# A change to a kernel

A Trainium2 kernel in raw Bass. Each change is traced through the code before it is run; then its result is given, and at the end why.

## The inputs

From the reference program:

~~~python
kernel_name = 'mk_macaron_d1_jaxref_r4_55c593'
_drawn_inputs = setup_inputs
def setup_inputs(seed: int=0):
    np.random.seed(seed)
    _w = jnp.asarray
    def _L0_attn_setup():
        import jax, jax.numpy as jnp
        import numpy as np
        B, L, D = (4, 512, 512)
        E, N, DT, DC = (1024, 16, 128, 4)
        EPS = 1e-05
        key = jax.random.key(seed)
        ks = jax.random.split(key, 12)
        s = lambda k, shape, scale: jax.random.normal(k, shape, jnp.float32) * scale
        return {'x': jax.random.normal(ks[0], (B, L, D), jnp.float32), 'norm_w': jnp.ones((D,), jnp.float32), 'W_skip': s(ks[1], (E, D), 0.02), 'W_in': s(ks[2], (E, D), 0.02), 'conv_w': s(ks[3], (E, 1, DC), 0.1), 'conv_b': jnp.zeros((E,), jnp.float32), 'Wd1': s(ks[4], (DT, E), 0.02), 'Wd2': s(ks[5], (E, DT), 0.02), 'bd2': jnp.zeros((E,), jnp.float32), 'WB': s(ks[6], (N, E), 0.02), 'WC': s(ks[7], (N, E), 0.02), 'A_log': s(ks[8], (E, N), 0.5), 'W_D': jnp.ones((E,), jnp.float32), 'W_out': s(ks[9], (D, E), 0.02)}
    _L0_attn_in = _L0_attn_setup()
    def _L0_ffn_setup():
        import jax, jax.numpy as jnp
        import numpy as np
        def _sparsify_2to4(h):
            B, S, I = h.shape
            g = h.reshape(B, S, I // 4, 4)
            a = jnp.abs(g)
            _, idx = jax.lax.top_k(a, 2)
            pos = jnp.arange(4)
            mask = (pos == idx[..., 0:1]) | (pos == idx[..., 1:2])
            return (g * mask.astype(g.dtype)).reshape(B, S, I)
        key = jax.random.key(seed)
        k1, k2, k3, k4 = jax.random.split(key, 4)
        B, S, H, I = (4, 512, 512, 2048)
        x = jax.random.normal(k1, (B, S, H), dtype=jnp.float32)
        w_gate = jax.random.normal(k2, (H, I), dtype=jnp.float32) / np.sqrt(H)
        w_up = jax.random.normal(k3, (H, I), dtype=jnp.float32) / np.sqrt(H)
        w_down = jax.random.normal(k4, (I, H), dtype=jnp.float32) / np.sqrt(I)
        return {'x': x, 'w_gate': w_gate, 'w_up': w_up, 'w_down': w_down}
    _L0_ffn_in = _L0_ffn_setup()
    _d = {'L0_attn_x': _L0_attn_in['x'], 'L0_attn_norm_w': _L0_attn_in['norm_w'], 'L0_attn_W_skip': _L0_attn_in['W_skip'], 'L0_attn_W_in': _L0_attn_in['W_in'], 'L0_attn_conv_w': _L0_attn_in['conv_w'], 'L0_attn_conv_b': _L0_attn_in['conv_b'], 'L0_attn_Wd1': _L0_attn_in['Wd1'], 'L0_attn_Wd2': _L0_attn_in['Wd2'], 'L0_attn_bd2': _L0_attn_in['bd2'], 'L0_attn_WB': _L0_attn_in['WB'], 'L0_attn_WC': _L0_attn_in['WC'], 'L0_attn_A_log': _L0_attn_in['A_log'], 'L0_attn_W_D': _L0_attn_in['W_D'], 'L0_attn_W_out': _L0_attn_in['W_out'], 'L0_ffn_w_gate': _L0_ffn_in['w_gate'], 'L0_ffn_w_up': _L0_ffn_in['w_up'], 'L0_ffn_w_down': _L0_ffn_in['w_down']}
    _x0 = _d['L0_attn_x']
    _d['L0_attn_x'] = jax.random.normal(jax.random.fold_in(jax.random.key(seed), 1), (8, 512, 512), dtype=_x0.dtype)
    del _x0
    return _d
def setup_inputs(seed=0):
    import zlib
    import numpy as np
    out = dict(_drawn_inputs(seed))
    spreads = {'L0_attn_norm_w': (1.0, 0.2),
     'L0_attn_conv_b': (0.0, 0.1),
     'L0_attn_bd2': (0.0, 0.1),
     'L0_attn_W_D': (1.0, 0.2)}
    factors = {}
    for name, (base, spread) in spreads.items():
        noise = np.random.default_rng([zlib.crc32(name.encode()), seed]).standard_normal(out[name].shape)
        drawn = base * np.exp(spread * noise) if base else spread * noise
        out[name] = jnp.asarray(drawn.astype(out[name].dtype))
    for name, factor in factors.items():
        out[name] = (out[name] * factor).astype(out[name].dtype)
    return out
~~~

## The kernel

This version passes the check below. Parts that the changes do not touch are left out, as marked.

~~~python
import numpy as np
import concourse.bass as bass
from concourse import mybir
from contextlib import ExitStack
B, L, D = 8, 512, 512
E, N, DT, DC = 1024, 16, 128, 4
I = 2048
P = 128
KD = D // P
KE = E // P
QUADS = I // (4 * P)
UNITS = N * KE
STEP = 2 * QUADS
RING = 3
SLOTS = 4
RAWS = 8
AHEAD = SLOTS - 1
EPS = 1e-05
C_NORM = 0
# ... lines 20 to 23 left out
C_WD = C_AL + KE * N
# ... lines 25 to 28 left out
START_JOBS = 2 + KE
# ... lines 30 to 32 left out
ADD_LAST = (15, 17, 18, 19)
# ... lines 34 to 42 stand in the diff
        self.reg = None
        self.start = None
        self.per = {}
    def count(self, name):
        return self.n.get(name, 0)
    def add(self, name, k=1):
        self.n[name] = self.count(name) + k
    def enter(self, reg, per):
        self.reg, self.per, self.start = reg, per, dict(self.n)
# ... lines 52 to 57 left out
    def at(self, name, value=None):
        value = self.count(name) if value is None else value
        if self.reg is None or not self.per.get(name):
            return max(value, 0)
        return self.reg * self.per[name] + value
class Body:
    def __init__(self, b, ffn1, ffn2, scan, project, norm_next, reg=None, steps=8):
        self.b, self.reg = b, reg
        self.kinds = ([("G" if ffn1 else None)] * 4 + [("F" if ffn2 else None)] * 4)[8 - steps:]
        self.scan, self.project, self.norm_next = scan, project, norm_next
        self.split = b == -1
        self.ticks = steps * STEP
        self.units = STEP * sum(k is not None for k in self.kinds)
        self.first_step = next((s for s, k in enumerate(self.kinds) if k), None)
        self.side = []
        self.at_tick = []
        for tick in range(self.ticks):
            s, q = divmod(tick, STEP)
            new = []
            if ffn2 and steps == 8 and tick in (NORM_F, NORM_F + 2):
# ... lines 78 to 98 stand in the diff
        return next(tick for tick, units in enumerate(self.units_at) if u in units)
    def row(self, offset):
        return self.b + offset if self.reg is None else self.reg + (self.b + offset)
def per_body():
    full = Body(1, True, True, True, True, True)
    per = {"product_ready": full.units + KD + START_JOBS, "side_ready": len(full.side)}
    banks = [BANK_DT, BANK_BC] + BANK_OUT + BANK_DL
    for k in range(4):
# ... lines 107 to 113 stand in the diff
    for name in ("conv_ready", "u_ready", "gated_ready"):
        per[name] = KE
# ... lines 116 to 130 stand in the diff
    f32, r32, bf16 = mybir.dt.float32, mybir.dt.float32r, mybir.dt.bfloat16
# ... lines 132 to 134 left out
    with ctx:
        def sb(name, shape, dt=f32):
            return ctx.enter_context(nc.sbuf_tensor(name, shape, dt))
# ... lines 138 to 140 left out
        x1_dram = nc.dram_tensor("x1_dram", [B, P, KD, L], f32).ap()
# ... lines 142 to 160 stand in the diff
        y = sb("y", [P, KE, L])
        delta = sb("delta", [P, KE, L])
        du = sb("du", [P, KE, L])
        Bb = [sb(f"Bb{k}", [P, L]) for k in range(2)]
        Cb = [sb(f"Cb{k}", [P, L]) for k in range(2)]
# ... lines 166 to 172 stand in the diff
        skb = [sq[:, k, :] for k in range(2)]
# ... lines 174 to 188 stand in the diff
            prologue()
# ... lines 190 to 206 left out
        def _(sp):
# ... lines 208 to 211 left out
            def load_raw(n):
                s, q = divmod(n, STEP)
                sp.dma_start(raw[n % RAWS], ffn_w[s, q // 2, q % 2]).then_inc(sem[f"raw_loaded_{n % RAWS}"], 16)
            def store_split(n):
# ... lines 216 to 221 stand in the diff
            def store_out(body):
                for k in range(2):
                    sp.wait_ge(sem[f"side_read_{k}"], w.at(f"side_read_{k}"))
                sp.dma_start(row_of(out, body, -1), F[:]).then_inc(sem["res_f_free"], 16)
                w.add("res_f_free", 16)
            def load_mam(k, src):
# ... lines 228 to 246 stand in the diff
                for tick in range(body.ticks):
# ... lines 248 to 253 stand in the diff
                                sp.wait_ge(sem["split_ready"], tick - 1)
# ... lines 255 to 257 left out
                    elif body.kinds[s]:
                        n = tick - STEP * body.first_step
# ... lines 260 to 269 stand in the diff
                    if body.project:
                        e, odd = divmod(tick - PROJECT + 2, 2)
                        if not odd and 0 <= e < KE:
                            if e < 2:
                                sp.wait_ge(sem["product_ready"], w.at("product_ready", g0))
                            else:
                                sp.wait_ge(sem["side_ready"], w.at("side_ready", s0 + body.index(("skip", e - 2)) + 1))
                            load_mam(e % 2, mam_w[e])
                        if tick == NORM_M + 2:
# ... lines 279 to 298 stand in the diff
                    k = body.index(("skip", e))
                    sp.wait_ge(sem[f"side_read_{k % 2}"], w.at(f"side_read_{k % 2}", uses[k % 2] + k // 2 + 1))
                    sp.dma_start(row_of(skip_dram, body, 1)[:, e, :], skb[e % 2]).then_inc(sem[f"skip_stored_{e % 2}"], 16)
                    w.add(f"skip_stored_{e % 2}", 16)
                e, odd = divmod(tick - PROJECT - 5, 2)
                if not odd and 0 <= e < KE:
# ... lines 305 to 311 stand in the diff
                done = w.count("product_ready")
                if body.scan:
                    if body.project:
                        sp.wait_ge(sem["side_ready"], w.at("side_ready", s0 + body.index(("skip", KE - 1)) + 1))
# ... lines 316 to 330 left out
                    sp.wait_ge(sem["bank_read_1"], w.at("bank_read_1", w.count("bank_read_1") + 2))
                    sp.dma_start(bc_dram, bcs).then_inc(sem["bc_stored"], 16)
# ... lines 333 to 335 left out
                    sp.wait_ge(sem["bc_stored"], w.at("bc_stored"))
# ... lines 337 to 342 left out
                for c in range(CHUNKS):
# ... lines 344 to 348 left out
                    if body.project:
                        if c == 0:
                            for k in range(2):
                                sp.wait_ge(sem[f"u_stored_{k}"], w.at(f"u_stored_{k}"))
                            if body.split:
                                sp.wait_ge(sem["split_ready"], body.units)
# ... lines 355 to 372 stand in the diff
            def head():
# ... lines 374 to 382 left out
            sp.wait_ge(sem["res_f_free"], w.at("res_f_free"))
            sp.wait_ge(sem["x1_stored"], w.at("x1_stored"))
# ... lines 385 to 388 left out
            sp.wait_ge(sem["bc_stored"], w.at("bc_stored"))
        @block.tensor
        def _(pe):
# ... lines 392 to 406 left out
            def side_product(pairs):
                bank = side_bank()
                for k, (lhsT, rhs) in enumerate(pairs):
                    mm = nc.tensor.matmul(bank[:], lhsT, rhs, start=(k == 0), stop=(k == len(pairs) - 1))
                mm.then_inc(sem["side_ready"], 1)
            def variance():
# ... lines 413 to 415 left out
                    pe.wait_ge(sem["squares_ready"], w.at("squares_ready"))
# ... lines 417 to 419 left out
                        mm.then_inc(sem["squares_read"], 1)
                mm.then_inc(sem["side_ready"], 1)
            def mean(x):
                side_product([(ones[:], x[:, k, :]) for k in range(KD)])
# ... lines 424 to 430 stand in the diff
                            pe.wait_ge(sem[f"side_read_{k}"], w.at(f"side_read_{k}"))
# ... lines 432 to 447 stand in the diff
                    if part == 0:
                        weights(f"mam_loaded_{e % 2}")
                        if e == 0:
                            pe.wait_ge(sem["normed_ready"], w.at("normed_ready"))
                    side_product([(wmam[e % 2][:, part + k, :], zm[:, k, :]) for k in range(KD)])
            out_read = {}
            def run(body, prev):
                for bank in range(4):
                    out_read[bank] = w.count(f"bank_read_{bank}")
                for tick in range(body.ticks):
                    s, q = divmod(tick, STEP)
                    if body.kinds[s]:
# ... lines 460 to 463 left out
                            pe.wait_ge(sem["normed_ready"], w.at("normed_ready"))
# ... lines 465 to 468 left out
                        hi, lo = wunit[q % SLOTS][:, 0], wunit[q % SLOTS][:, 1]
                        product(2 * (j % 2) + up_side, [(part[:, k, :], x[:, k, :]) for k in range(KD)
                                                        for part, x in ((hi, zhi), (hi, zlo), (lo, zhi))])
# ... lines 472 to 478 stand in the diff
                    w.add(f"bank_read_{BANK_DT}")
# ... lines 480 to 494 left out
                    pe.wait_ge(sem["x_loaded"], w.at("x_loaded"))
# ... lines 496 to 528 left out
                pe.wait_ge(sem["const_ready"], 1)
                w.add("x_loaded", 16)
                pe.wait_ge(sem["x_loaded"], w.at("x_loaded"))
# ... lines 532 to 538 left out
        def _(act):
            w = Walk()
            def squares(src, mean_at, half):
                if half == 0:
                    k = mean_at % 2
                    act.wait_ge(sem["normed_ready"], w.at("normed_ready"))
                    act.wait_ge(sem[f"side_read_{k}"], w.at(f"side_read_{k}", mean_at // 2 + 1))
                else:
                    w.add("squares_read")
                    act.wait_ge(sem["squares_read"], w.at("squares_read"))
                nc.scalar.activation(sq[:], src[:, 2 * half:2 * half + 2, :], ACT.Square).then_inc(sem["squares_ready"], 1)
            def root(var_at):
# ... lines 551 to 562 stand in the diff
            def split_high(n):
                act.wait_ge(sem[f"raw_loaded_{n % RAWS}"], 16 * (n // RAWS + 1))
                if n >= SLOTS:
# ... lines 566 to 577 stand in the diff
                n, e = divmod(u, KE)
                act.wait_ge(sem["state_ready"], w.at("state_ready", u0 + u - RING + 1))
                nc.scalar.activation(decay[u % RING][:], delta[:, e, :], ACT.Exp, scale=aneg[:, e, n:n + 1]).then_inc(sem["decay_ready"], 1)
            def run(body, prev):
# ... lines 582 to 584 left out
                    act.wait_ge(sem["delta_ready"], w.at("delta_ready"))
# ... lines 586 to 593 stand in the diff
                    act.wait_ge(sem[f"skip_stored_{e % 2}"], w.at(f"skip_stored_{e % 2}", k0 + 16 * (e // 2)))
                    nc.scalar.activation(skb[e % 2], side[k % 2][:], ACT.Silu).then_inc(sem[f"side_read_{k % 2}"], 1)
                def silu_u(e):
                    act.wait_ge(sem["conv_ready"], w.at("conv_ready", c0 + e + 1))
                    nc.scalar.activation(cv[e % 2][:], cv[e % 2][:], ACT.Silu).then_inc(sem["u_ready"], 1)
# ... lines 599 to 622 left out
                for tick in range(body.ticks + 1):
                    s, q = divmod(tick, STEP)
                    done = (s, q // 2 - 1) if q else (s - 1, 3)
                    done = done if q % 2 == 0 and tick and body.kinds[done[0]] else None
# ... lines 627 to 634 stand in the diff
                        project(tick)
# ... lines 636 to 645 left out
                    for u in units[2:]:
# ... lines 647 to 652 stand in the diff
                            act.wait_ge(sem["side_read_0"], w.at("side_read_0", (k + 2) // 2))
                            act.wait_ge(sem["side_read_1"], w.at("side_read_1", (k + 1) // 2))
                        act.wait_ge(sem["x1_stored"], w.at("x1_stored"))
                        act.dma_start(H[:], row_of(x1_dram, body, 0)).then_inc(sem["x1_loaded"], 16)
# ... lines 657 to 672 left out
                if body.scan:
                    act.wait_ge(sem["weighted_ready"], w.at("weighted_ready"))
# ... lines 675 to 680 stand in the diff
                    nc.scalar.activation(dts[:], main[BANK_DT][:], ACT.Copy).then_inc(sem[f"bank_read_{BANK_DT}"], 1)
# ... lines 682 to 703 left out
                act.wait_ge(sem["bc_stored"], w.at("bc_stored"))
# ... lines 705 to 710 left out
                act.wait_ge(sem["side_ready"], w.at("side_ready", w.count("side_ready")))
# ... lines 712 to 757 left out
        def _(dve):
# ... lines 759 to 763 left out
            def centre(k, at, x):
                dve.wait_ge(sem["side_ready"], w.at("side_ready", at + 1))
                nc.vector.tensor_tensor(zm[:], x[:], side[k][:].unsqueeze(1).broadcast_to([P, KD, L]),
                                        ALU.subtract).then_inc(sem[f"side_read_{k}"], 1)
            def add_eps(k, at):
                dve.wait_ge(sem["side_ready"], w.at("side_ready", at + 1))
# ... lines 770 to 778 left out
                nc.vector.tensor_tensor(zlo[:], zm[:], zhi[:], ALU.subtract).then_inc(sem["normed_ready"], 1)
                w.add("normed_ready")
            def split_low(n):
                dve.wait_ge(sem["high_ready"], n + 1)
                nc.vector.tensor_tensor(wunit[n % SLOTS][:, 1], raw[n % RAWS], wunit[n % SLOTS][:, 0],
                                        ALU.subtract).then_inc(sem["split_ready"], 1)
            def rms_eps(k, at):
                dve.wait_ge(sem["side_ready"], w.at("side_ready", at + 1))
# ... lines 787 to 792 left out
                last.then_inc(sem["normed_ready"], 1)
                w.add("normed_ready")
            def pair(s, j):
                gate, up_bank = 2 * (j % 2), 2 * (j % 2) + 1
                w.add("product_ready", 2)
# ... lines 798 to 804 stand in the diff
                w.add("magnitude_ready", 4)
                dve.wait_ge(sem["magnitude_ready"], w.at("magnitude_ready"))
                dve.wait_ge(sem["hidden_ready"], w.at("hidden_ready"))
# ... lines 808 to 812 left out
                    ins.then_inc(sem["quad_compared"], 1)
                    w.add("quad_compared")
                    dve.wait_ge(sem["quad_compared"], w.at("quad_compared"))
# ... lines 816 to 822 left out
            def select(s, members):
# ... lines 824 to 833 stand in the diff
# ... lines 834 to 840 left out
                if (q, part) == (3, 0):
# ... lines 842 to 852 stand in the diff
                dve.wait_ge(sem["side_ready"], w.at("side_ready", k + 1))
                nc.vector.scalar_tensor_tensor(dst[:, t, :], side[k % 2][:], 0.5, src[:, t, :],
                                               ALU.mult, ALU.add).then_inc(sem[f"side_read_{k % 2}"], 1)
            def convolve(body, s0, e, c0, v0):
# ... lines 857 to 863 stand in the diff
                    ins = nc.vector.scalar_tensor_tensor(c[:], x[:, k:k + L], tap(k), c[:], ALU.mult, ALU.add)
                    if k < DC - 1:
                        own(ins)
                ins.then_inc(sem["conv_ready"], 1)
# ... lines 868 to 891 left out
                    dve.wait_ge(sem["x1_loaded"], w.at("x1_loaded"))
# ... lines 893 to 916 left out
            def run(body, prev):
# ... lines 918 to 927 left out
                for tick in range(body.ticks + 1):
# ... lines 929 to 932 left out
                    if tick:
                        for key in body.at_tick[tick - 1]:
                            if key[0] == "down":
# ... lines 936 to 944 stand in the diff
                        mean_at, var_at = norms["F"]
                        if tick == NORM_F + 1:
                            centre(mean_at % 2, mean_at, H)
# ... lines 948 to 970 left out
                    sparse = s and body.kinds[s - 1]
                    if sparse:
# ... lines 973 to 980 stand in the diff
                    times_c(u0, UNITS - 1)
# ... lines 982 to 987 left out
            def tail(body, s0, c0, v0, norms):
# ... lines 989 to 995 stand in the diff
# ... lines 996 to 1013 left out
                if body.project:
# ... lines 1015 to 1018 left out
                    for half in range(2):
# ... lines 1020 to 1027 left out
                            dve.wait_ge(sem["product_ready"], bc_done)
# ... lines 1029 to 1035 stand in the diff
            def head(x):
# ... lines 1037 to 1042 left out
                inverse()
# ... lines 1044 to 1052 stand in the diff
                head(G)
# ... lines 1054 to 1059 left out
        def _(pool):
# ... lines 1061 to 1079 left out
            def run(body, prev):
# ... lines 1081 to 1087 left out
                for u in range(UNITS - RING, UNITS):
                    sum_states(u0, u)
# ... lines 1090 to 1099 stand in the diff
def kernel(L0_attn_x, L0_attn_norm_w, L0_attn_W_skip, L0_attn_W_in, L0_attn_conv_w, L0_attn_conv_b, L0_attn_Wd1,
# ... lines 1101 to 1108 left out
    down = a(L0_ffn_w_down).reshape(QUADS, P, 4, KD, P).transpose(0, 3, 1, 2, 4)
# ... lines 1110 to 1128 left out
~~~

## The check

Each version is built for the chip and then run in the instruction-level simulator with its race detector on. The run must end, and the outputs must be finite and agree with the reference within bounds. A version can fail by a data race, a semaphore race, a deadlock, NaN or inf, wrong values, a read of memory that it has not written, or a refusal by the build. The simulator fills memory that was never written with NaN and refuses most reads of bytes that still belong to an earlier tile. The race detector takes semaphore waits and drains, with what follows from them, as order. Queue order serves between TensorE's matmuls and transposes, except in the row-tile case below; on another engine it does not order a compute instruction's write after an earlier compute instruction's read, whatever the distance. It also counts as data races, when nothing orders them, two engines on one PSUM bank and 32-partition quadrant, reads included; two matmuls from different row tiles of one tiling mode into one bank and quadrant; and two Pool instructions in which different Q7 cores both read or both write the same 16 partitions, the cores being counted from each operand's start partition. A wait on an engine's compute instruction covers its earlier compute instructions. Most reads of SBUF or PSUM bytes last written under another tensor's name are refused, padding included.

## Change 1, to the kernel above

~~~diff
--- before.py
+++ after.py
@@ -34,9 +34,9 @@
 SQUARES_G, ROOT_G = 11, 14
 NORM_F = 3 * STEP
 FINISH_F = 4 * STEP
-NORM_M = 5 * STEP
-LOAD_H = 6 * STEP + 2
-PROJECT = 5 * STEP + 6
+NORM_M = 5 * STEP + 1
+LOAD_H = 6 * STEP + 4
+PROJECT = NORM_M + 6
 class Walk:
     def __init__(self):
         self.n = {}
@@ -78,21 +78,27 @@
                 new.append(("mean" if tick == NORM_F else "var", "F"))
             if project and tick in (NORM_M, NORM_M + 2):
                 new.append(("mean" if tick == NORM_M else "var", "M"))
-            if q >= 4 and s > 0 and self.kinds[s - 1]:
-                new.append(("down", s - 1, q - 4))
+            for ds, t in ((s - 1, q - 5), (s - 2, q + 3)):
+                if 0 <= t < KD and ds >= 0 and self.kinds[ds]:
+                    new.append(("down", ds, t))
             if project and 0 <= tick - PROJECT < 2 * KE:
                 e, skip = divmod(tick - PROJECT, 2)
                 new.append(("skip" if skip else "in", e))
             self.at_tick.append(new)
             self.side += new
-        passes = [(3 * KD if self.kinds[tick // STEP] else 2 * KD) + 4 * KD * len(self.at_tick[tick]) for tick in range(self.ticks)]
+        passes = [(3 * KD if self.kinds[tick // STEP] else 2 * KD) + sum(3 * KD if key[0] == "down" else 4 * KD for key in self.at_tick[tick])
+                  for tick in range(self.ticks)]
         self.lead = LEAD if scan else 0
         ends = [self.lead + (UNITS - LEAD) * sum(passes[:tick + 1]) // sum(passes) if scan else 0 for tick in range(self.ticks)]
         self.units_at = [range(a, b) for a, b in zip([self.lead] + ends, ends)]
+        if self.kinds[-1]:
+            self.side.append(("down", steps - 2, KD - 1))
         if norm_next:
             self.side += [("mean", "G"), ("var", "G")]
         if self.kinds[-1]:
             self.side += [("down", steps - 1, t) for t in range(KD)]
+    def down_tick(self, s, t):
+        return STEP * (s + 1) + 5 + t
     def index(self, key):
         return self.side.index(key)
     def tick_of(self, u):
@@ -107,7 +113,7 @@
         per[f"bank_read_{k}"] = full.units // 4 + banks.count(k)
     for k in range(2):
         per[f"side_read_{k}"] = len(full.side) // 2
-    per.update({"magnitude_ready": 32, "quad_compared": 8, "hidden_ready": 8, "squares_ready": 6, "squares_read": 3,
+    per.update({"magnitude_ready": 32, "quad_compared": 8, "selected_ready": 16, "hidden_high_ready": 16, "hidden_ready": 16, "squares_ready": 6, "squares_read": 3,
                 "root_ready": 3, "normed_ready": 3, "dve_step": 1 + 3 + 2 * 2 + 8 * 2 + KE * (DC - 1), "log_step": 4})
     for name in ("decay_ready", "input_ready", "state_ready", "weighted_ready", "sum_ready"):
         per[name] = UNITS
@@ -116,15 +122,15 @@
     per.update({"log_ready": 2, "delta_ready": 2, "du_ready": 2, "first_term_ready": CHUNKS, "gated_used": CHUNKS - 1})
     for k in range(SLOTS):
         per[f"unit_loaded_{k}"] = 16 * full.units // SLOTS
-    for t in range(KD):
-        per[f"down_loaded_{t}"] = 16 * 8
+    for k in range(2):
+        per[f"down_loaded_{k}"] = 16 * 8 * KD // 2
     for k in range(2):
         per[f"mam_loaded_{k}"] = 16 * ((KE + CHUNKS) // 2 + (k == 0))
         per[f"bc_loaded_{k}"] = 32 * N // 2
         per[f"u_stored_{k}"] = per[f"skip_stored_{k}"] = 16 * KE // 2
     for c in range(CHUNKS):
         per[f"y_loaded_{c}"] = 16
-    per.update({"bc_stored": 16, "x_loaded": 16, "x1_loaded": 16, "x1_stored": 16, "res_f_free": 16,
+    per.update({"bc_stored": 16, "x_loaded": 16, "residual_loaded": 16, "x1_loaded": 16, "x1_stored": 16, "res_f_free": 16,
                 "u_loaded_0": 16, "u_loaded_1": 16, "skip_loaded": 16})
     return per
 def build(nc, x_in, ffn_w, down_w, mam_w, out_w, wdt_in, wbc_in, wd2_in, small_in, out):
@@ -142,19 +148,23 @@
         skip_dram = nc.dram_tensor("skip_dram", [B, P, KE, L], f32).ap()
         u_dram = nc.dram_tensor("u_dram", [P, KE, L], f32).ap()
         hl_dram = nc.dram_tensor("hl_dram", [QUADS, 4, 2, P, 2, KD, P], f32).ap()
+        hl_down_dram = nc.dram_tensor("hl_down_dram", [QUADS, KD, P, 2, 4, P], f32).ap()
         wunit = [sb(f"wunit{k}", [P, 2, KD, P], r32) for k in range(SLOTS)]
-        wdown = [sb(f"wdown{t}", [P, 4, P]) for t in range(KD)]
+        wdown = [sb(f"wdown{k}", [P, 2, 4, P], r32) for k in range(2)]
         wmam = [sb(f"wmam{k}", [P, KE, P]) for k in range(2)]
         wbc = sb("wbc", [P, KE, 2 * N])
         wd2 = sb("wd2", [P, E])
         small = sb("small", [P, SMALL])
         aneg = sb("aneg", [P, KE, N])
         ones = sb("ones", [P, P])
-        G, H, F = (sb(name, [P, KD, L]) for name in ("res_g", "res_h", "res_f"))
+        G, H = (sb(name, [P, KD, L]) for name in ("res_g", "res_h"))
+        F = G
         zhi = sb("zhi", [P, KD, L], r32)
         zlo = sb("zlo", [P, KD, L], r32)
         zm = sb("zm", [P, KD, L])
-        h = [sb(f"h{k}", [P, 4, L]) for k in range(2)]
+        hraw = sb("hraw", [P, 5, L])
+        hhi = sb("hhi", [P, 4, L], r32)
+        hlo = sb("hlo", [P, 4, L], r32)
         ab = sb("ab", [P, 4, L])
         cmp = sb("cmp", [P, 6, L], bf16)
         wins = sb("wins", [P, 4, L], bf16)
@@ -166,7 +176,7 @@
         db = [sb(f"db{k}", [P, L]) for k in range(RING)]
         hs = [sb(f"hs{k}", [P, L]) for k in range(2)]
         pr = [sb(f"pr{k}", [P, L]) for k in range(RING)]
-        up = [sb(f"up{k}", [P, DC - 1 + L]) for k in range(2)]
+        up = sb("up", [P, DC - 1 + L])
         cv = [sb(f"cv{k}", [P, L]) for k in range(2)]
         sq = sb("sq", [P, 2, L])
         rt, rs = sq[:, 0, :], sq[:, 1, :]
@@ -174,15 +184,19 @@
         raw = [y[:, k, :].rearrange("p (k m) -> p k m", k=KD) for k in range(RAWS)]
         bcs = pr[0][0:2 * N, :]
         dts = hs[0]
-        soft = h[0]
+        soft = hraw[:, 0:4, :]
+        raw_down = [delta[:, k, :].rearrange("p (j d) -> p j d", j=4) for k in range(4)]
         main = [pb(f"main{k}") for k in range(4)]
         side = [pb(f"side{k}") for k in range(2)]
         decay = [pb("decay0"), pb("decay1"), sb("decay2", [P, L])]
         sem = {name: ctx.enter_context(nc.semaphore(name)) for name in
                ["params_loaded", "const_ready", "aneg_ready", "high_ready", "split_ready", *PER,
-                *(f"raw_loaded_{k}" for k in range(RAWS)), *(f"split_stored_{k}" for k in range(SLOTS))]}
+                "down_high_ready", "down_split_ready", *(f"raw_down_loaded_{k}" for k in range(4)),
+                *(f"down_stored_{k}" for k in range(2)), *(f"raw_loaded_{k}" for k in range(RAWS)), *(f"split_stored_{k}" for k in range(SLOTS))]}
         PARAMS = 3
         block = ctx.enter_context(nc.Block())
+        def member(s, j):
+            return hraw[:, 4 if j == 0 and s % 2 else j, :]
         def row_of(dram, body, offset):
             return dram[bass.ds(body.row(offset), 1)].rearrange("o p k t -> (o p) k t")
         def batches(eng, walk, run, prologue, epilogue):
@@ -216,6 +230,13 @@
                 s, q = divmod(n, STEP)
                 sp.wait_ge(sem["split_ready"], n + 1)
                 sp.dma_start(hl_dram[s, q // 2, q % 2], wunit[n % SLOTS][:].bitcast(f32)).then_inc(sem[f"split_stored_{n % SLOTS}"], 16)
+            def load_raw_down(d):
+                s, t = divmod(d, KD)
+                sp.dma_start(raw_down[d % 4], down_w[s, t]).then_inc(sem[f"raw_down_loaded_{d % 4}"], 16)
+            def store_down(d):
+                s, t = divmod(d, KD)
+                sp.wait_ge(sem["down_split_ready"], d + 1)
+                sp.dma_start(hl_down_dram[s, t], wdown[t % 2][:].bitcast(f32)).then_inc(sem[f"down_stored_{t % 2}"], 16)
             def load_bc(n):
                 for dst, row in ((Bb[n % 2], n), (Cb[n % 2], N + n)):
                     sp.dma_start(dst[:], bc_dram[row:row + 1, :].broadcast_to([P, L])).then_inc(sem[f"bc_loaded_{n % 2}"], 16)
@@ -228,19 +249,18 @@
                 sp.dma_start(wmam[k][:], src).then_inc(sem[f"mam_loaded_{k}"], 16)
             def run(body, prev):
                 g0, s0, u0 = w.count("product_ready"), w.count("side_ready"), w.count("weighted_ready")
-                n0, c0 = w.count("normed_ready"), w.count("u_ready")
+                c0 = w.count("u_ready")
                 uses = {k: w.count(f"side_read_{k}") for k in range(2)}
-                b1 = w.count("bank_read_1")
                 def spread(n):
                     sp.wait_ge(sem["weighted_ready"], w.at("weighted_ready", u0 + KE * (n - 1)))
                     load_bc(n)
                 def load_down(s, t):
-                    if body.kinds[s]:
-                        if s and body.kinds[s - 1]:
-                            sp.wait_ge(sem["side_ready"], w.at("side_ready", s0 + body.index(("down", s - 1, t)) + 1))
-                        else:
-                            sp.wait_ge(sem["side_ready"], w.at("side_ready", s0))
-                        sp.dma_start(wdown[t][:], down_w[s % 4, t]).then_inc(sem[f"down_loaded_{t}"], 16)
+                    before = ("down", s, t - 2) if t >= 2 else ("down", s - 1, t + 2)
+                    if before in body.side:
+                        sp.wait_ge(sem["side_ready"], w.at("side_ready", s0 + body.index(before) + 1))
+                    else:
+                        sp.wait_ge(sem["side_ready"], w.at("side_ready", s0))
+                    sp.dma_start(wdown[t % 2][:].bitcast(f32), hl_down_dram[s % 4, t]).then_inc(sem[f"down_loaded_{t % 2}"], 16)
                 for n in range(2, N if body.scan else 0):
                     if KE * (n - 1) < body.lead:
                         spread(n)
@@ -248,6 +268,12 @@
                     s, q = divmod(tick, STEP)
                     if tick == 1 and prev and prev.kinds[-1] == "F":
                         store_out(prev)
+                    if tick == 4 and prev and body.kinds[0] == "G":
+                        if prev.kinds[-1] == "F":
+                            sp.wait_ge(sem["res_f_free"], w.at("res_f_free"))
+                        else:
+                            sp.wait_ge(sem["x1_stored"], w.at("x1_stored"))
+                        sp.dma_start(G[:], row_of(x_in, body, 1)).then_inc(sem["residual_loaded"], 16)
                     if body.split and body.kinds[s]:
                         if tick + RAWS - 2 < body.units:
                             if tick >= 2:
@@ -260,10 +286,17 @@
                         if n + AHEAD < body.units:
                             sp.wait_ge(sem["product_ready"], w.at("product_ready", g0 + n))
                             load_unit(n + AHEAD)
-                    if q >= 5:
-                        load_down(s, q - 5)
-                    if q == 0 and s:
-                        load_down(s - 1, KD - 1)
+                    for ds in range(max(s - 2, 0), s + 1):
+                        for t in range(KD if body.kinds[ds] else 0):
+                            at = body.down_tick(ds, t)
+                            if body.split:
+                                d = KD * ds + t
+                                if tick == at:
+                                    store_down(d)
+                                    if d + 4 < QUADS * KD:
+                                        load_raw_down(d + 4)
+                            elif tick == (at - 1 if t >= 2 else at - 4):
+                                load_down(ds, t)
                     for n in range(2, N if body.scan else 0):
                         if KE * (n - 1) >= body.lead and tick == body.tick_of(KE * (n - 1)) + 1:
                             spread(n)
@@ -279,20 +312,14 @@
                             sp.wait_ge(sem["side_ready"], w.at("side_ready", s0 + body.index(("mean", "M")) + 1))
                             sp.dma_start(row_of(x1_dram, body, 1), G[:]).then_inc(sem["x1_stored"], 16)
                             w.add("x1_stored", 16)
-                        if tick == PROJECT + 2 and body.norm_next:
-                            sp.wait_ge(sem["x1_stored"], w.at("x1_stored"))
-                            sp.wait_ge(sem["normed_ready"], w.at("normed_ready", n0 + (body.kinds[-1] is not None) + 1))
-                            sp.dma_start(G[:], row_of(x_in, body, 2)).then_inc(sem["x_loaded"], 16)
-                            w.add("x_loaded", 16)
                         store_tiles(body, tick, s0, c0, uses)
-                load_down(len(body.kinds) - 1, KD - 1)
                 w.add("product_ready", body.units)
                 w.add("weighted_ready", UNITS if body.scan else 0)
                 if body.project:
                     for tick in range(body.ticks, PROJECT + 2 * KE + 6):
                         store_tiles(body, tick, s0, c0, uses)
                     w.add("u_ready", KE)
-                tail(body, s0, u0, b1, uses)
+                tail(body, s0, load_down)
             def store_tiles(body, tick, s0, c0, uses):
                 e, odd = divmod(tick - PROJECT - 3, 2)
                 if not odd and 0 <= e < KE:
@@ -305,7 +332,18 @@
                     sp.wait_ge(sem["u_ready"], w.at("u_ready", c0 + e + 1))
                     sp.dma_start(u_dram[:, e, :], cv[e % 2][:]).then_inc(sem[f"u_stored_{e % 2}"], 16)
                     w.add(f"u_stored_{e % 2}", 16)
-            def tail(body, s0, u0, b1, uses):
+            def tail(body, s0, load_down):
+                if body.norm_next:
+                    sp.wait_ge(sem["side_ready"], w.at("side_ready", s0 + body.index(("skip", KE - 1)) + 1))
+                    sp.dma_start(zm[:], row_of(x_in, body, 2)).then_inc(sem["x_loaded"], 16)
+                    w.add("x_loaded", 16)
+                if body.split:
+                    for k in range(2):
+                        sp.wait_ge(sem[f"down_stored_{k}"], 16 * QUADS * KD // 2)
+                last = len(body.kinds) - 1
+                if body.kinds[last]:
+                    load_down(last, 0)
+                    load_down(last, 1)
                 if body.project:
                     sp.wait_ge(sem["side_ready"], w.at("side_ready", s0 + body.index(("skip", KE - 2)) + 1))
                     load_mam(0, wdt_in)
@@ -355,18 +393,22 @@
                         sp.dma_start(y[:, 2 * c:2 * c + 2, :], u_dram[:, 2 * c:2 * c + 2, :]).then_inc(sem[f"y_loaded_{c}"], 16)
                     if body.scan and c + 2 < CHUNKS:
                         load_mam((c + 1) % 2, out_w[c + 2])
+                if body.kinds[last]:
+                    load_down(last, 2)
+                    load_down(last, 3)
                 for k in range(2):
                     w.add(f"side_read_{k}", len(body.side) // 2)
                 w.add("side_ready", len(body.side))
                 w.add("normed_ready", ((body.kinds[-1] is not None) if len(body.kinds) == 8 else 0) + body.project + body.norm_next)
             def prologue():
-                w.add("res_f_free", 16)
                 for dst, src in ((small[:], small_in), (wbc[:], wbc_in), (wd2[:], wd2_in)):
                     sp.dma_start(dst, src).then_inc(sem["params_loaded"], 16)
                 sp.dma_start(G[:], x_in[0]).then_inc(sem["x_loaded"], 16)
                 w.add("x_loaded", 16)
                 for n in range(RAWS - 2):
                     load_raw(n)
+                for d in range(4):
+                    load_raw_down(d)
                 for n in range(2):
                     store_split(n)
                 head()
@@ -424,7 +466,7 @@
             def weights(name):
                 w.add(name, 16)
                 pe.wait_ge(sem[name], w.at(name))
-            def run_side(key):
+            def run_side(key, split=False):
                 if key[0] == "mean":
                     if key[1] == "M":
                         for k in range(2):
@@ -432,16 +474,20 @@
                     if key[1] == "F":
                         for bank in BANK_OUT:
                             pe.wait_ge(sem[f"bank_read_{bank}"], w.at(f"bank_read_{bank}", out_read[bank]))
-                    mean({"M": G, "F": H, "G": G}[key[1]])
+                    mean({"M": G, "F": H, "G": zm}[key[1]])
                 elif key[0] == "var":
                     variance()
                 elif key[0] == "down":
                     _, s, t = key
                     if t == 0:
-                        w.add("hidden_ready")
+                        w.add("hidden_ready", 2)
                         pe.wait_ge(sem["hidden_ready"], w.at("hidden_ready"))
-                    weights(f"down_loaded_{t}")
-                    side_product([(wdown[t][:, j, :], h[s % 2][:, j, :]) for j in range(4)])
+                    if split:
+                        pe.wait_ge(sem["down_split_ready"], KD * s + t + 1)
+                    else:
+                        weights(f"down_loaded_{t % 2}")
+                    hi, lo = wdown[t % 2][:, 0], wdown[t % 2][:, 1]
+                    side_product([(part[:, j, :], x[:, j, :]) for j in range(4) for part, x in ((hi, hhi), (hi, hlo), (lo, hhi))])
                 else:
                     e = key[1]
                     part = 0 if key[0] == "in" else KD
@@ -472,7 +518,9 @@
                     if body.project and tick == PROJECT:
                         w.add("normed_ready")
                     for key in body.at_tick[tick]:
-                        run_side(key)
+                        run_side(key, body.split)
+                if body.kinds[-1]:
+                    run_side(("down", len(body.kinds) - 2, KD - 1))
                 if body.project:
                     weights("mam_loaded_0")
                     pe.wait_ge(sem[f"bank_read_{BANK_DT}"], w.at(f"bank_read_{BANK_DT}"))
@@ -551,12 +599,14 @@
                 k = var_at % 2
                 act.wait_ge(sem[f"side_read_{k}"], w.at(f"side_read_{k}", var_at // 2 + 1))
                 nc.scalar.activation(rt, rt, ACT.Sqrt).then_inc(sem["root_ready"], 1)
-            def silu(s, j):
+            def silu(s, j, before):
                 gate, up_bank = 2 * (j % 2), 2 * (j % 2) + 1
                 w.add("product_ready")
                 act.wait_ge(sem["product_ready"], w.at("product_ready"))
-                act.wait_ge(sem[f"bank_read_{up_bank}"], w.at(f"bank_read_{up_bank}"))
-                nc.scalar.activation(h[s % 2][:, j, :], main[gate][:], ACT.Silu).then_inc(sem[f"bank_read_{gate}"], 1)
+                if j in (1, 2) and before:
+                    w.add("hidden_ready")
+                    act.wait_ge(sem["hidden_ready"], w.at("hidden_ready"))
+                nc.scalar.activation(member(s, j), main[gate][:], ACT.Silu).then_inc(sem[f"bank_read_{gate}"], 1)
                 w.add(f"bank_read_{gate}")
                 w.add("product_ready")
                 w.add(f"bank_read_{up_bank}")
@@ -566,12 +616,26 @@
                     act.wait_ge(sem["product_ready"], n - SLOTS + 1)
                     act.wait_ge(sem[f"split_stored_{n % SLOTS}"], 16 * (n // SLOTS))
                 nc.scalar.activation(wunit[n % SLOTS][:, 0], raw[n % RAWS], ACT.Copy).then_inc(sem["high_ready"], 1)
+            def hidden_high(s, members, free):
+                w.add("selected_ready")
+                act.wait_ge(sem["selected_ready"], w.at("selected_ready"))
+                act.wait_ge(sem["side_ready"], w.at("side_ready", free))
+                for j in members:
+                    last = nc.scalar.activation(hhi[:, j, :], member(s, j), ACT.Copy)
+                last.then_inc(sem["hidden_high_ready"], 1)
+            def split_down_high(d, s0, body):
+                s, t = divmod(d, KD)
+                act.wait_ge(sem[f"raw_down_loaded_{d % 4}"], 16 * (d // 4 + 1))
+                if d >= 2:
+                    act.wait_ge(sem["side_ready"], s0 + body.index(("down", *divmod(d - 2, KD))) + 1)
+                    act.wait_ge(sem[f"down_stored_{d % 2}"], 16 * (d // 2))
+                nc.scalar.activation(wdown[d % 2][:, 0], raw_down[d % 4], ACT.Copy).then_inc(sem["down_high_ready"], 1)
             def magnitude(s, j):
                 up_bank = 2 * (j % 2) + 1
                 act.wait_ge(sem[f"bank_read_{up_bank}"], w.at(f"bank_read_{up_bank}"))
                 if j == 0:
                     act.wait_ge(sem["quad_compared"], w.at("quad_compared"))
-                nc.scalar.activation(ab[:, j, :], h[s % 2][:, j, :], ACT.Abs).then_inc(sem["magnitude_ready"], 1)
+                nc.scalar.activation(ab[:, j, :], member(s, j), ACT.Abs).then_inc(sem["magnitude_ready"], 1)
                 if j == 3:
                     w.add("quad_compared")
             def unit(u0, u):
@@ -586,8 +650,8 @@
                 def copy_in(e):
                     k = s0 + body.index(("in", e))
                     act.wait_ge(sem["side_ready"], w.at("side_ready", k + 1))
-                    act.wait_ge(sem["conv_ready"], w.at("conv_ready", c0 + e - 1))
-                    nc.scalar.activation(up[e % 2][:, DC - 1:], side[k % 2][:], ACT.Copy).then_inc(sem[f"side_read_{k % 2}"], 1)
+                    act.wait_ge(sem["conv_ready"], w.at("conv_ready", c0 + e))
+                    nc.scalar.activation(up[:, DC - 1:], side[k % 2][:], ACT.Copy).then_inc(sem[f"side_read_{k % 2}"], 1)
                 def silu_skip(e):
                     k = s0 + body.index(("skip", e))
                     act.wait_ge(sem["side_ready"], w.at("side_ready", k + 1))
@@ -627,8 +691,12 @@
                     units = body.units_at[tick] if tick < body.ticks else range(0)
                     for u in units[:2]:
                         unit(u0, u)
+                    sparse = s and body.kinds[s - 1]
+                    free = s0 + body.index(("down", s - 2, KD - 1)) + 1 if s >= 2 and body.kinds[s - 2] else s0
+                    if sparse and q == 4:
+                        hidden_high(s - 1, (2, 3), free)
                     if done:
-                        silu(*done)
+                        silu(*done, done[0] and body.kinds[done[0] - 1])
                     if body.split and tick + AHEAD < body.units:
                         split_high(tick + AHEAD)
                     if body.project:
@@ -647,6 +715,12 @@
                         unit(u0, u)
                     if done:
                         magnitude(*done)
+                    if sparse and q == 3:
+                        hidden_high(s - 1, (0, 1), free)
+                    if body.split:
+                        for d in range(QUADS * KD):
+                            if tick == body.down_tick(*divmod(d, KD)) - 1:
+                                split_down_high(d, s0, body)
                     if body.scan and tick == LOAD_H:
                         if body.kinds[-1]:
                             k = s0 + body.index(("down", 4, KD - 1))
@@ -675,6 +749,12 @@
                     act.wait_ge(sem["skip_stored_0"], w.at("skip_stored_0", k0))
                     act.wait_ge(sem["skip_stored_1"], w.at("skip_stored_1", k0))
                     act.dma_start(delta[:], row_of(skip_dram, body, 0)).then_inc(sem["skip_loaded"], 16)
+                last = len(body.kinds) - 1
+                if body.kinds[last]:
+                    for members in ((0, 1), (2, 3)):
+                        hidden_high(last, members, s0 + body.index(("down", last - 1, KD - 1)) + 1)
+                    w.add("hidden_ready", 2)
+                    act.wait_ge(sem["hidden_ready"], w.at("hidden_ready"))
                 if body.project:
                     w.add("product_ready")
                     act.wait_ge(sem["product_ready"], w.at("product_ready"))
@@ -798,7 +878,7 @@
                 w.add(f"bank_read_{gate}")
                 dve.wait_ge(sem["product_ready"], w.at("product_ready"))
                 dve.wait_ge(sem[f"bank_read_{gate}"], w.at(f"bank_read_{gate}"))
-                nc.vector.tensor_tensor(h[s % 2][:, j, :], main[up_bank][:], h[s % 2][:, j, :],
+                nc.vector.tensor_tensor(member(s, j), main[up_bank][:], member(s, j),
                                         ALU.mult).then_inc(sem[f"bank_read_{up_bank}"], 1)
                 w.add(f"bank_read_{up_bank}")
             def magnitudes():
@@ -824,10 +904,19 @@
                 tests = ((ALU.is_ge, 2.0), (ALU.is_ge, 1.0), (ALU.is_ge, 0.0), (ALU.is_le, 1.0))
                 for i in members:
                     op, least = tests[i]
-                    ins = nc.vector.scalar_tensor_tensor(h[s % 2][:, i, :], wins[:, i, :], least, h[s % 2][:, i, :], op, ALU.mult)
-                    if i == 3:
-                        ins.then_inc(sem["hidden_ready"], 1)
-                        w.add("hidden_ready")
+                    last = nc.vector.scalar_tensor_tensor(member(s, i), wins[:, i, :], least, member(s, i), op, ALU.mult)
+                last.then_inc(sem["selected_ready"], 1)
+            def hidden_low(s, members):
+                w.add("hidden_high_ready")
+                dve.wait_ge(sem["hidden_high_ready"], w.at("hidden_high_ready"))
+                for i in members:
+                    last = nc.vector.tensor_tensor(hlo[:, i, :], member(s, i), hhi[:, i, :], ALU.subtract)
+                last.then_inc(sem["hidden_ready"], 1)
+                w.add("hidden_ready")
+            def split_down_low(d):
+                dve.wait_ge(sem["down_high_ready"], d + 1)
+                nc.vector.tensor_tensor(wdown[d % 2][:, 1], raw_down[d % 4], wdown[d % 2][:, 0],
+                                        ALU.subtract).then_inc(sem["down_split_ready"], 1)
             def sparsify(s, q, part):
                 if (q, part) == (1, 0):
                     magnitudes()
@@ -842,11 +931,20 @@
                     select(s - 1, (0, 1))
                 if (q, part) == (3, 1):
                     select(s - 1, (2, 3))
+                if (q, part) == (4, 0):
+                    hidden_low(s - 1, (0, 1))
+                if (q, part) == (4, 1):
+                    hidden_low(s - 1, (2, 3))
             def add_down(body, s0, s, t):
                 k = s0 + body.index(("down", s, t))
                 src, dst = (G, G) if body.kinds[s] == "G" else (H if s % 4 == 0 else F, F)
-                if s == 4 or (len(body.kinds) == 4 and s == 0):
-                    dve.wait_ge(sem["res_f_free"], w.at("res_f_free"))
+                if body.kinds[s] == "G" and s + t == 0 and not body.split:
+                    w.add("residual_loaded", 16)
+                    dve.wait_ge(sem["residual_loaded"], w.at("residual_loaded"))
+                if body.kinds[s] == "F" and s % 4 == 0:
+                    if w.count("res_f_free"):
+                        dve.wait_ge(sem["res_f_free"], w.at("res_f_free"))
+                    dve.wait_ge(sem["x1_stored"], w.at("x1_stored"))
                 if s % 4:
                     before = s0 + body.index(("down", s - 1, t))
                     dve.wait_ge(sem[f"side_read_{before % 2}"], w.at(f"side_read_{before % 2}", before // 2 + 1))
@@ -857,7 +955,7 @@
                 k = s0 + body.index(("in", e))
                 dve.wait_ge(sem[f"side_read_{k % 2}"], w.at(f"side_read_{k % 2}", k // 2 + 1))
                 dve.wait_ge(sem[f"u_stored_{e % 2}"], w.at(f"u_stored_{e % 2}", v0 + 16 * (e // 2)))
-                c, x = cv[e % 2], up[e % 2]
+                c, x = cv[e % 2], up
                 tap = lambda k: small[:, C_CW + e * DC + k:C_CW + e * DC + k + 1]
                 own(nc.vector.tensor_scalar(c[:], x[:, 0:L], tap(0), small[:, C_CB + e:C_CB + e + 1], ALU.mult, ALU.add))
                 for k in range(1, DC):
@@ -936,9 +1034,6 @@
                                 add_down(body, s0, key[1], key[2])
                     if tick == body.ticks:
                         break
-                    done = (s, q // 2 - 1) if q else (s - 1, 3)
-                    if q % 2 == 0 and tick and body.kinds[done[0]]:
-                        pair(*done)
                     if body.split and tick + AHEAD < body.units:
                         split_low(tick + AHEAD)
                     if "F" in norms:
@@ -973,8 +1068,17 @@
                         sparsify(s, q, 0)
                     for u in units[1:2]:
                         run_unit(u0, u)
+                    done = (s, q // 2 - 1) if q else (s - 1, 3)
+                    if q % 2 == 0 and tick and body.kinds[done[0]]:
+                        pair(*done)
                     if sparse:
                         sparsify(s, q, 1)
+                    if body.split:
+                        for d in range(QUADS * KD):
+                            if tick == body.down_tick(*divmod(d, KD)) - 1:
+                                split_down_low(d)
+                    if body.project and tick == NORM_M + 2:
+                        w.add("x1_stored", 16)
                     for u in units[2:]:
                         run_unit(u0, u)
                 if body.scan:
@@ -989,7 +1093,8 @@
                 s = len(body.kinds) - 1
                 if body.kinds[s]:
                     pair(s, 3)
-                    for q in range(1, 4):
+                    add_down(body, s0, s - 1, KD - 1)
+                    for q in range(1, 5):
                         for part in range(2):
                             sparsify(s + 1, q, part)
                 if body.scan:
@@ -1029,7 +1134,7 @@
                         nc.vector.tensor_tensor(du[:, es, :], delta[:, es, :], du[:, es, :], ALU.mult).then_inc(sem["du_ready"], 1)
                         if half == 0 and body.norm_next:
                             mean_at, _ = norms["G"]
-                            centre(mean_at % 2, mean_at, G)
+                            centre(mean_at % 2, mean_at, zm)
                 w.add("side_ready", len(body.side))
                 for k in range(2):
                     w.add(f"side_read_{k}", len(body.side) // 2)
@@ -1044,9 +1149,8 @@
                 scale()
                 split_input()
             def prologue():
-                w.add("res_f_free", 16)
                 dve.wait_ge(sem["params_loaded"], 16 * PARAMS)
-                dve.wait_ge(sem["const_ready"], 3)
+                dve.wait_ge(sem["const_ready"], 2)
                 dve.wait_ge(sem["x_loaded"], 16)
                 for n in range(AHEAD):
                     split_low(n)
@@ -1090,10 +1194,8 @@
                 for name in ("state_ready", "weighted_ready", "sum_ready"):
                     w.add(name, UNITS)
             def prologue():
-                nc.gpsimd.memset(F[:, 0, 0:1], 0.0).then_inc(sem["res_f_free"], 16)
                 nc.gpsimd.memset(ones[:], 1.0 / D).then_inc(sem["const_ready"], 1)
-                for k in range(2):
-                    nc.gpsimd.memset(up[k][:, 0:DC - 1], 0.0).then_inc(sem["const_ready"], 1)
+                nc.gpsimd.memset(up[:, 0:DC - 1], 0.0).then_inc(sem["const_ready"], 1)
             batches(pool, w, run, prologue, lambda prev: None)
 def _tiles(v):
     return v.reshape(-1, P).T
~~~

### Trace

1. The diff, in order.
- NORM_M becomes 41, LOAD_H 52, PROJECT 47 (STEP = 8, since QUADS = 4).
- Body: `down` keys move to q 5..7 of step s+1 and q 0 of step s+2; `down(steps-2, 3)` is appended to `side` ahead of the G norm.
- PER: `selected_ready`, `hidden_high_ready` and `hidden_ready` 16 each; `residual_loaded` 16; `down_loaded_0/1` 256.
- Buffers: `wdown` becomes two hi/lo slots; `F = G`; `h` becomes `hraw` (5 rows), `hhi`, `hlo`; one `up`; `raw_down` lies over `delta`; `soft` over `hraw`.
- SP: residual load into G at tick 4, next input into `zm` in the tail, store and load of down weights.
- PE: three products per down pair; G mean from `zm`.
- ACT: `silu` loses its up-bank wait and gains one on `hidden_ready`; `hidden_high`, `split_down_high` are new.
- DVE: `hidden_low`, `split_down_low`, `pair` moved later, new residual waits.
- Pool: the F memset goes, one `up` memset remains.

2. Space. Out: F 8192, two `h` 16384, one `up` 2060, together 26636 bytes a partition. In: `hraw` 10240, `hhi` 8192, `hlo` 8192, together 26624. `wdown` stays at 8192. The growth is -12 bytes before padding, so space closes.

3. Down schedule. For s = 1, q = 5, 6, 7 gives t = 0, 1, 2 of step 0, and tick 16 (`s - 2, q + 3`) gives t = 3. `down_tick(0, 3)` = 8 + 5 + 3 = 16 agrees. In the last step, down(6,3) would be tick 64; PE issues it after the ticks and DVE adds it after `pair(s, 3)`, matching the `side` order. Side count stays 32 + 6 + 16 = 54, so parity is kept.

4. Down weights. Sixteen splits; slot k gets eight stores, 8 × 16 = 128, equal to `16 * QUADS * KD // 2`. `split_down_high(d)` waits for product d-2 and for the store of d-2; for d = 15 it runs at tick 39, ahead of the product at tick 40. `load_raw_down(d + 4)` follows `down_split_ready >= d + 1`, so `raw_down[d % 4]` is free. In body 0 the first load waits for `side_ready` s0, and the tail has waited for the stores, so `hl_down_dram` is written first. Loads on one slot are separated by the `before` wait. This closes.

5. G shared with F. Can an F sum overwrite x1 before it is stored? `add_down(4,0)` comes at DVE tick 46; the walk adds 16 to `x1_stored` at tick 43 and `dve.wait_ge(sem["x1_stored"], ...)` waits for it. Can the residual load hit the outgoing F? `store_out` at tick 1 waits for all side reads, and tick 4 waits for `res_f_free`; after a body without F it waits for `x1_stored`. DVE waits for `residual_loaded` before `add_down(0,0)`. These lines order G. The DVE addition to `res_f_free` is in left-out lines.

6. `zm` and `up`. The `zm` load waits for skip 7, the last product reading `zm`; `centre` then works in place. `up` is rewritten only after `conv_ready` c0 + e, i.e. after conv e-1. Its padding is covered by `const_ready` 2: the ones and one `up` memset. These close.

7. `hraw` reuse. Row 0 alternates with row 4 by step, but rows 1 to 3 are reused every step. At q = 3 ACT does `hidden_high(s-1, (0,1))`; at q = 4 DVE does `hidden_low(s-1, (0,1))`, which reads row 1; also at q = 4 ACT does `silu(s, 1)`, which writes row 1. Only `if j in (1, 2) and before: w.add("hidden_ready")` and its wait separate them. Is the count right on every body?
DVE increments `hidden_ready` twice per sparse step. ACT adds one at j = 1 and one at j = 2 of the following step, and two in the tail if `kinds[last]`.
In a full body, s = 1..7 add 14 and the tail 2, total 16, equal to PER.

8. The split body. It has b = -1, so there is no earlier row for a second FFN. Could its kinds nevertheless end in F? `split_low` and the down stores run for QUADS = 4 steps and `split_ready` is awaited at `body.units`, with `store_out` of row b-1 = -2 meaningless; so kinds are G ×4, then None ×4.
DVE sparsifies steps 0..3: 8 increments. ACT adds for s = 1, 2, 3: 6. At tick 32 `done` is (3,3), j = 3, which adds nothing. At tick 34 `body.kinds[4]` is None, so `done` is None. In the tail `kinds[last]` is None. ACT's walk leaves the body at 6 against a semaphore of 8.
Body 0 would sparsify row 1 in its first FFN and has no second FFN either (row -1), so it ends 12 against 16. A left-out ACT line could in principle add the two, but the name enters the printed ACT code only through the two added places, and the count there is 2 short.

9. Body 0, step 1, j = 1, tick 12. Needed: 8 + 1 = 9. ACT waits for 6 + 1 = 7, already met by the previous body. Does something else order ACT's write of row 1 after DVE's read in `hidden_low(0, (0,1))`?
- `hidden_high(0, (2,3))`, just before, waits for `selected_ready` from DVE tick 11; the read is at tick 12.
- `product_ready` comes from PE, whose down(0,0), which does need `hidden_ready`, is issued at tick 13, after this product.
- The decay units before `silu` are `units[:2]`, waiting for state u-2, a unit of tick 11 or before; `sparsify(s, q, 0)` stands after tick 12's first unit.
- `magnitude(1, 0)` at tick 10 waits for `pair(1, 0)`, earlier than the read.
- The dropped up-bank wait would reach only an earlier pair.
Nothing orders the write after the read. DVE's `hidden_low` itself waits for `hidden_high_ready`, which ACT raised at tick 11, so the two can overlap.

10. Consequence and remaining places. In body 1 and the loop the lag is 4, so `silu(s, 1)` stays unguarded. No wait becomes unmeetable, since ACT's counts are too low, so there is no hang. In the DVE order the read precedes `pair(s, 1)`, which needs `silu(s, 1)`, and `hidden_low` needs only earlier ACT work, so there is no cycle. PE and DVE counts are right: PE adds 2 at every t = 0. The f32r operands are written by ACT, DVE or bitcast DMA in the same form as `wunit`.

11. Weighing. Splits, G/F sharing and `zm` close. The `hidden_ready` walk on ACT falls behind in bodies whose last steps are empty, leaving row 1 of `hraw` with an ACT write and a DVE read unordered from body 0 on every schedule the detector considers. The forecast is a data race, with wrong values only as a later effect.

Verdict before the run: it fails with a data race (chance of passing: 10 in 100).

### Result

The version deadlocked.

~~~text
DeadlockException: Deadlock detected!
simulate(): machine quiescent with 9 timeline(s) still parked — deadlock:
  Core 0: DVE waits for ACT, ACT waits for DVE.
  The program has branches, so an instruction said to be still to come may never run.
  Core 0: DVE is stuck at I-14122 (TensorTensor, kernel.py:863): high_ready (Sem103) is 15 and must be >= 16. ACT I-10250 (Activation, kernel.py:618) would add 1, but comes 2 instructions after I-10246, where ACT is stuck; 16 more instructions would add to it.
  Core 0: ACT is stuck at I-10246 (Activation, kernel.py:609): hidden_ready (Sem117) is 0 and must be >= 1. DVE I-14125 (TensorTensor, kernel.py:913) would add 1, but comes 2 instructions after I-14122, where DVE is stuck; 79 more instructions would add to it.
  Core 0: PL is stuck at I-22132 (EventSemaphore, just before kernel.py:1175): du_ready (Sem134) is 0 and must be >= 1. DVE I-14431 (TensorTensor, kernel.py:1134) would add 1, but comes 193 instructions after I-14122, where DVE is stuck; 9 more instructions would add to it.
  Core 0: SP is stuck at I-123 (DMACopy, kernel.py:232): split_ready (Sem104) is 15 and must be >= 16. DVE I-14122 (TensorTensor, kernel.py:863) would add 1, but DVE is stuck at it; 16 more instructions would add to it.
  Core 0: PE is stuck at I-2278 (EventSemaphore, just before kernel.py:452): hid
~~~

## Trying a fix

DVE I-14122 is `split_low(15)` in tick 12 of the split body: it needs `high_ready` 16 and finds 15. ACT I-10246 is `silu(1, 1)` of that tick: it needs `hidden_ready` 1 and finds 0. ACT raises `high_ready` in `split_high(15)`, after `silu`; DVE raises `hidden_ready` in `hidden_low(0, (0, 1))`, after `split_low(15)`. The added `silu` wait closed this circle; PL, SP and PE stand behind it, and PE's line is cut. ACT must do the tick's other work before `silu`, as DVE now does before `pair`. Moving only `split_high` would likely leave the same circle open for the projections and norms, so `silu` goes behind them. Step 8 found a separate slip: without a following FFN step, ACT counts 6 of 8 `hidden_ready`; two must be added.

~~~diff
--- before.py
+++ after.py
@@ -696,6 +696,6 @@
                     if sparse and q == 4:
                         hidden_high(s - 1, (2, 3), free)
-                    if done:
-                        silu(*done, done[0] and body.kinds[done[0] - 1])
+                    if sparse and q == 6 and not body.kinds[s]:
+                        w.add("hidden_ready", 2)
                     if body.split and tick + AHEAD < body.units:
                         split_high(tick + AHEAD)
@@ -712,4 +712,6 @@
                             if tick == (FINISH_F if which == "F" else PROJECT):
                                 w.add("normed_ready")
+                    if done:
+                        silu(*done, done[0] and body.kinds[done[0] - 1])
                     for u in units[2:]:
                         unit(u0, u)
~~~

`split_high(15)` needs only products 0 to 11 and an earlier store, so both engines pass tick 12. DVE reaches `pair` after its norm and projection work, so the later `silu` should close no new circle. The count becomes 8 in the split body and 16 after body 0. Space is unchanged. The left-out ACT lines now before `silu` are a risk, and the rest of this large change has never run past tick 12. Chance of passing: 60 in 100.

The patched version passed the check.

The run confirms that the circle at tick 12 is gone; the patched version was not run on a chip. "needs only products 0 to 11 and an earlier store" leaves out `raw_loaded_7`. That the projections and norms would keep the circle open is a guess at left-out lines. The patch adds more order than shown needed: `silu` now also follows the projections and norms. "ACT must do the tick's other work before `silu`, as DVE now does before `pair`" says too much: `units[2:]` and the down-weight splits still come after `silu` on ACT and after `pair` on DVE. Placing `split_low` behind the `sparsify` call that holds `hidden_low` would also break the reported circle. No run tested the count alone.

## Why change 1 failed

Two in-order queues deadlock when each is stopped at a wait whose increment stands behind the other's wait; the code and the message show it. The Trainium skill's TensorE page calls ACT and DVE strict FIFO, so a chip would hang too. Before the change `silu` waited for `product_ready` and an earlier bank read and for nothing later in DVE's tick, so ACT always reached `split_high`.

The trace in hindsight. Step 10 went wrong: "`hidden_low` needs only earlier ACT work, so there is no cycle". It checked `hidden_low`'s own wait, not the instructions ahead of it on DVE. The same step's "No wait becomes unmeetable, since ACT's counts are too low, so there is no hang" is false too: at tick 12 of the split body the count is right, and the wait still cannot be met.

Step 8 mentioned `split_low` but never placed it, though the printed context shows it ahead of the `sparsify` calls, and ACT's `silu` ahead of `split_high`. Step 9 traced tick 12 only in body 0, where these splits do not run.

Step 11 put the race first, yet the run stops in the split body before body 0 begins. The count in step 8 is supported by the printed lines, and the patched version adds the missing 2. Whether the failing version would have raced next was not run.

To carry over. When a change puts a new wait ahead of existing work on one queue, list what the other queue must finish before the increment, including unrelated waits that stand ahead of it on that queue, in every body variant.
